# A change to a kernel

A Trainium2 kernel in raw Bass. Each change is traced through the code before it is run; then its result is given, and at the end why.

## The kernel

This version passes the check below.

~~~python
import concourse.bass as bass
import numpy as np
from concourse import mybir
from contextlib import ExitStack
P = 128
BATCH = 2048
TILES = BATCH // P
D = 128
TABLES = 26
SLOTS = TABLES + 1
PAD = 32
NG = SLOTS - 1
HALF = SLOTS // 2
PAIRS = SLOTS * (SLOTS - 1) // 2
N1, N2 = 512, 256
C1 = N1 // P
PARTS = 2
ALWAYS = 16
SOMETIMES = 4
HOT = TABLES - ALWAYS
HOT_BASE = HOT - SOMETIMES
FOUR = 4
BLOCKS = P // PAD
TILE_COLUMNS = BLOCKS * (1 + ALWAYS // FOUR)
BOTTOM_SLOT = ALWAYS + SOMETIMES
ROWS = 128
RING = 5
XTILES = 4
WIDE = 2 * P
STAGES = 5
ONEHOTS = 3
BOTTOMS = 6
PIECE_MAX = 4
PAIR = 2
HALF_ROWS = PAIR * PAD
GROUPS_PER_BLOCK = PAD // 4
CHUNKS = [min(P, PAIRS - P * c) for c in range(-(-PAIRS // P))]
GROUPS = TILES // 2
HOTS = [HOT_BASE, HOT, HOT, HOT, HOT_BASE, HOT, HOT, HOT]
FIRST = [sum(HOTS[:n]) for n in range(GROUPS + 1)]
LOOKUPS = [(n, u) for n in range(GROUPS) for u in range(HOTS[n])]
UNITS = []
for _t in range(TILES):
    if HOTS[_t // 2] == HOT_BASE:
        UNITS.append((_t, None))
    UNITS += [(_t, _j) for _j in range(BLOCKS)]
UNITS_OF = {b: [n for n, (t, j) in enumerate(UNITS) if BLOCKS * t + (j or 0) == b] for b in range(TILES * BLOCKS)}
JOBS = [(2 * m, 2 * m + 1) for m in range(GROUPS - 1)] + [(TILES - 2,), (TILES - 1,)]
JOB_OF = {t: (g, tiles.index(t)) for g, tiles in enumerate(JOBS) for t in tiles}
def hot_slot(u):
    return BOTTOM_SLOT + 1 + u if u < HOT_BASE else ALWAYS + u - HOT_BASE
def pieces(chunks):
    count = -(-chunks // PIECE_MAX)
    return [-(-chunks * h // count) for h in range(count + 1)]
def pick(rows):
    order = sorted(range(TABLES), key=lambda f: (rows[f], f))
    return order[:HOT], sorted(order[HOT:])
def features(hot, gathered):
    return [1 + f for f in gathered + hot[HOT_BASE:]] + [0] + [1 + f for f in hot[:HOT_BASE]]
def pair_row(a, b):
    f, g = min(a, b), max(a, b)
    return f * SLOTS - f * (f + 1) // 2 + g - f - 1
def folded_pairs():
    out = []
    for e in range(HALF, HALF + PAIRS):
        r, c = e // NG, e % NG
        if c >= HALF - r:
            out.append((HALF - r, c + 1))
        else:
            out.append((HALF + r, HALF + 1 + r + c))
    return out
def build(nc, table, rows_in, hot_ids, hot_tables, bottom_t, w1, b1, w2, row_vecs, out):
    fp32, fp32r, i16, i32 = mybir.dt.float32, mybir.dt.float32r, mybir.dt.int16, mybir.dt.int32
    ALU = mybir.AluOpType
    ACT = mybir.ActivationFunctionType
    HC = [t.shape[1] // D for t in hot_tables]
    HC_MAX = max(HC)
    PIECE = [pieces(c) for c in HC]
    FIRST_PIECE = [sum(len(p) - 1 for p in PIECE[:u]) for u in range(HOT + 1)]
    PIECE_OF = [(u, h) for u in range(HOT) for h in range(len(PIECE[u]) - 1)]
    ASKED = [(i, u, h) for i, (n, u) in enumerate(LOOKUPS) for h in range(len(PIECE[u]) - 1)]
    ASKED_AT = {(i, h): p for p, (i, u, h) in enumerate(ASKED)}
    PRODUCTS = [[PARTS * sum(HC[:u]) for u in range(h + 1)] for h in HOTS]
    SLICES = BLOCKS * 2
    with ExitStack() as ctx:
        def sb(name, shape, dt=fp32):
            return ctx.enter_context(nc.sbuf_tensor(name, shape, dt))
        def ps(name, shape, dt=fp32):
            return ctx.enter_context(nc.psum_tensor(name, shape, dt))
        def sem(name):
            return ctx.enter_context(nc.semaphore(name))
        ident = sb("ident", [P, P])
        rows_sb = sb("rows_sb", [P, (TILES + 1) * TILE_COLUMNS], i32)
        idx = rows_sb[:, 0:TILES * TILE_COLUMNS]
        X = sb("X", [P, RING, BLOCKS, D])
        XT = sb("XT", [P, XTILES, P, PAD])
        ids_wide = sb("ids_wide", [ROWS, HOT, WIDE], i16)
        row_number = sb("row_number", [P, HC_MAX], i16)
        row_value = sb("row_value", [P, HC_MAX])
        stage_sb = sb("stage_sb", [ROWS, STAGES * PIECE_MAX * D])
        stage = [stage_sb[:, PIECE_MAX * D * s:PIECE_MAX * D * (s + 1)] for s in range(STAGES)]
        tab = [sb(f"tab{u}", [ROWS, PARTS, HC[u] * D], fp32r) for u in range(HOT)]
        onehot = [sb(f"onehot{s}", [ROWS, PIECE_MAX, WIDE], fp32r) for s in range(ONEHOTS)]
        bottomT = sb("bottomT", [P, BOTTOMS, P])
        gram_sb = sb("gram_sb", [P, NG, PAD])
        Z = sb("Z", [P, NG, PAD])
        folded = sb("folded", [P, HALF + 1, NG])
        fill_mask = sb("fill_mask", [P, HALF - 1, HALF - 1])
        w1_sb = sb("w1_sb", [P, len(CHUNKS) + 1, N1])
        w2_sb = sb("w2_sb", [P, C1, N2])
        b1_sb = sb("b1_sb", [P, C1])
        vec_sb = sb("vec_sb", [P, 2, N2])
        h1T = stage_sb[:, 0:C1 * 2 * P].rearrange("p (c s) -> p c s", c=C1)
        zt_at = [C1 * 2 * P + len(CHUNKS) * 2 * P * s for s in range(3)]
        ZT = [stage_sb[:, zt_at[s]:zt_at[s + 1]].rearrange("p (c t s) -> p c t s", t=2, s=P) for s in range(2)]
        h2 = sb("h2", [P, N2])
        y = sb("y", [P, TILES])
        xt_ps = [ps(f"xt_ps{b}", [P, 512]) for b in range(2)]
        gram_ps = ps("gram_ps", [P, 2, 512])
        hot_ps = [ps(f"hot_ps{b}", [P, 512]) for b in range(2)]
        zh_ps = ps("zh_ps", [P, 512])
        h1_ps = ps("h1_ps", [P, 512])
        rows_loaded = sem("rows_loaded")
        idx_ready = sem("idx_ready")
        gathered = [sem(f"gathered{g}") for g in range(RING)]
        ids_low_in = sem("ids_low_in")
        ids_high_in = sem("ids_high_in")
        stage_in = [sem(f"stage_in{s}") for s in range(STAGES)]
        bottom_in = [sem(f"bottom_in{s}") for s in range(BOTTOMS // 2)]
        w1_in = sem("w1_in")
        w2_in = sem("w2_in")
        b1_in = sem("b1_in")
        vecs_in = sem("vecs_in")
        ident_zero = sem("ident_zero")
        ident_ready = sem("ident_ready")
        mask_ones = sem("mask_ones")
        mask_ready = sem("mask_ready")
        rows_counted = sem("rows_counted")
        row_values = sem("row_values")
        pads_zero = sem("pads_zero")
        part0 = sem("part0")
        part1 = sem("part1")
        onehot_ready = sem("onehot_ready")
        piece_used = sem("piece_used")
        hot_full = sem("hot_full")
        hot_placed = sem("hot_placed")
        bottom_placed = sem("bottom_placed")
        xt_full = sem("xt_full")
        xt_moved = [sem(f"xt_moved{b}") for b in range(2)]
        gram_full = sem("gram_full")
        gram_kept = sem("gram_kept")
        z_ready = sem("z_ready")
        folded_high = sem("folded_high")
        folded_all = sem("folded_all")
        zt_full = sem("zt_full")
        zt_moved = sem("zt_moved")
        h1_full = sem("h1_full")
        h1_moved = sem("h1_moved")
        h2_full = sem("h2_full")
        h2_moved = sem("h2_moved")
        prod_done = sem("prod_done")
        y_out = sem("y_out")
        block = ctx.enter_context(nc.Block())
        def wait(eng, s, value):
            if value > 0:
                eng.wait_ge(s, value)
        def zt_bank(t):
            return zh_ps if t < TILES - 1 else xt_ps[0]
        def h1_bank(g, c):
            if g < len(JOBS) - 1:
                return h1_ps[:, 2 * P * (c % 2):2 * P * (c % 2) + P * len(JOBS[g])]
            return (h1_ps, xt_ps[1], hot_ps[0], hot_ps[1])[c][:, 0:P]
        def slice_of(b):
            n = b // SLICES + 1
            if n == GROUPS:
                return n, 0, 0
            return n, PRODUCTS[n][-1] * (b % SLICES) // SLICES, PRODUCTS[n][-1] * (b % SLICES + 1) // SLICES
        def ended(b):
            n, low, high = slice_of(b)
            return [FIRST[n] + u for u in range(HOTS[n % GROUPS]) if low < PRODUCTS[n % GROUPS][u + 1] <= high]
        def pieces_ended(b):
            n, low, high = slice_of(b)
            return [ASKED_AT[FIRST[n] + u, h] for u in range(HOTS[n % GROUPS]) for h in range(len(PIECE[u]) - 1)
                    if low < PRODUCTS[n % GROUPS][u] + PARTS * PIECE[u][h + 1] <= high]
        def is_last(p):
            i, u, h = ASKED[p]
            return h == len(PIECE[u]) - 2
        def wait_bottom(eng, t):
            eng.wait_ge(bottom_in[t // 2 % 3], 16 * (t // BOTTOMS + 1))
        @block.sync
        def _(sp):
            LOW = HOT // 2
            def load_low_ids(n):
                if n > 0:
                    sp.wait_ge(onehot_ready, ASKED_AT[FIRST[n - 1] + LOW, 0])
                sp.dma_start(ids_wide[:, 0:LOW, :], hot_ids[n:n + 1, 0:LOW, :].to_broadcast([ROWS, LOW, WIDE])
                             ).then_inc(ids_low_in, 16)
            def load_high_ids(n):
                wait(sp, onehot_ready, ASKED_AT[FIRST[n], 0])
                sp.dma_start(ids_wide[:, LOW:HOTS[n], :],
                             hot_ids[n:n + 1, LOW:HOTS[n], :].to_broadcast([ROWS, HOTS[n] - LOW, WIDE])
                             ).then_inc(ids_high_in, 16)
            def load_piece(q):
                u, h = PIECE_OF[q]
                begin, end = PIECE[u][h], PIECE[u][h + 1]
                wait(sp, part1, q - STAGES + 1)
                sp.dma_start(stage[q % STAGES][:, 0:D * (end - begin)], hot_tables[u][:, D * begin:D * end]
                             ).then_inc(stage_in[q % STAGES], 16)
            def load_bottom(k):
                slot = k % (BOTTOMS // 2)
                if k >= BOTTOMS // 2:
                    sp.wait_ge(h1_full, C1 * (k - BOTTOMS // 2 + 1))
                    sp.wait_ge(bottom_placed, 2 * (k - BOTTOMS // 2 + 1))
                sp.dma_start(bottomT[:, 2 * slot:2 * slot + 2, :], bottom_t[:, 2 * k:2 * k + 2, :]
                             ).then_inc(bottom_in[slot], 16)
            sp.dma_start(rows_sb[:], rows_in).then_inc(rows_loaded, 16)
            load_piece(0)
            load_low_ids(0)
            for q in range(1, STAGES):
                load_piece(q)
            load_high_ids(0)
            for q in range(STAGES, FIRST_PIECE[HOT_BASE]):
                load_piece(q)
            sp.dma_start(b1_sb[:], b1).then_inc(b1_in, 16)
            load_bottom(0)
            load_low_ids(1)
            for q in range(FIRST_PIECE[HOT_BASE], FIRST_PIECE[HOT_BASE + 1]):
                load_piece(q)
            load_high_ids(1)
            for q in range(FIRST_PIECE[HOT_BASE + 1], FIRST_PIECE[HOT]):
                load_piece(q)
            load_bottom(1)
            load_bottom(2)
            sp.dma_start(w1_sb[:], w1).then_inc(w1_in, 16)
            sp.dma_start(w2_sb[:], w2).then_inc(w2_in, 16)
            sp.dma_start(vec_sb[:], row_vecs.to_broadcast([P, 2, N2])).then_inc(vecs_in, 16)
            for n in range(2, GROUPS):
                load_low_ids(n)
                load_high_ids(n)
                if n >= BOTTOMS // 2:
                    load_bottom(n)
            sp.wait_ge(prod_done, TILES)
            sp.dma_start(out, y[:]).then_inc(y_out, 16)
            sp.wait_ge(y_out, 16)
        @block.gpsimd
        def _(pool):
            pool.memset(ident[:], 0.0).then_inc(ident_zero, 1)
            pool.wait_ge(ident_zero, 1)
            pool.affine_select(out=ident[:], in_=ident[:], compare_op=ALU.not_equal, fill=1.0, base=0,
                               pattern=[[-1, P]], channel_multiplier=1).then_inc(ident_ready, 1)
            pool.iota(row_number[:], pattern=[[ROWS, HC_MAX]], base=0, channel_multiplier=1
                      ).then_inc(rows_counted, 1)
            pool.memset(fill_mask[:], 1.0).then_inc(mask_ones, 1)
            pool.wait_ge(mask_ones, 1)
            pool.affine_select(out=fill_mask[:], in_=fill_mask[:], compare_op=ALU.is_ge, fill=0.0,
                               base=HALF - 2, pattern=[[-1, HALF - 1], [-1, HALF - 1]], channel_multiplier=0
                               ).then_inc(mask_ready, 1)
            pool.wait_ge(idx_ready, 1)
            for n, (t, j) in enumerate(UNITS):
                wait(pool, xt_full, n - RING + 1)
                for k in range(FOUR):
                    column = TILE_COLUMNS * t + (k if j is None else BLOCKS + FOUR * j + k)
                    pool.indirect_dma_start(X[:, n % RING, k, :], None, table,
                                            bass.IndirectOffsetOnAxis(idx[:, column:column + 1], 0)
                                            ).then_inc(gathered[n % RING], 16)
        @block.tensor
        def _(pe):
            def transposes(n):
                pe.wait_ge(gathered[n % RING], 16 * FOUR * (n // RING + 1))
                wait(pe, xt_moved[n % 2], n // 2)
                for k in range(FOUR):
                    mm = pe.transpose(xt_ps[n % 2][:, P * k:P * (k + 1)], X[:, n % RING, k, :], ident[:])
                mm.then_inc(xt_full, 1)
            def gram(b):
                t, j = b // BLOCKS, b % BLOCKS
                for n in UNITS_OF[b]:
                    pe.wait_ge(xt_moved[n % 2], n // 2 + 1)
                if j == 0:
                    pe.wait_ge(hot_placed, FIRST[t // 2 + 1])
                    pe.wait_ge(bottom_placed, t + 1)
                wait(pe, gram_kept, b - 1)
                for k in range(PAD // PAIR):
                    pos, rows, at = PAD * j + PAIR * k, HALF_ROWS * (k % 2), PAIR * NG * (k // 2)
                    pair = XT[:, t % XTILES, pos:pos + PAIR, :]
                    mm = pe.matmul(gram_ps[rows:rows + HALF_ROWS, b % 2, at:at + PAIR * NG],
                                   pair.rearrange("d s f -> d (s f)"), pair[:, :, 1:SLOTS], start=True, stop=True)
                mm.then_inc(gram_full, 1)
            def lookups(n, begin, end):
                for at in range(begin, end):
                    u = sum(1 for p in PRODUCTS[n][1:] if p <= at)
                    i = FIRST[n] + u
                    c, part = (at - PRODUCTS[n][u]) // PARTS, (at - PRODUCTS[n][u]) % PARTS
                    if at == PRODUCTS[n][u]:
                        wait(pe, hot_placed, i - 1)
                    h = sum(1 for begin in PIECE[u][1:] if begin <= c)
                    p = ASKED_AT[i, h]
                    if part == 0 and c == PIECE[u][h]:
                        if n < 2:
                            pe.wait_ge(part0, FIRST_PIECE[u] + h + 1)
                            pe.wait_ge(part1, FIRST_PIECE[u] + h + 1)
                        pe.wait_ge(onehot_ready, p + 1)
                    mm = pe.matmul(hot_ps[i % 2][:, 0:WIDE], tab[u][:, part, D * c:D * (c + 1)],
                                   onehot[p % ONEHOTS][:, c - PIECE[u][h], :],
                                   start=(c == 0 and part == 0), stop=(c == HC[u] - 1 and part == PARTS - 1))
                    if at + 1 == PRODUCTS[n][u + 1]:
                        mm.then_inc(hot_full, 1)
                    elif part == PARTS - 1 and c + 1 == PIECE[u][h + 1]:
                        mm.then_inc(piece_used, 1)
            def lookup_slice(b):
                n, low, high = slice_of(b)
                lookups(n, low, high)
            def z_transposes(t):
                pe.wait_ge(folded_all, t + 1)
                if t < TILES - 1:
                    wait(pe, zt_moved, t)
                    wait(pe, h2_moved, t - 1 if t % 2 == 1 else t - 2)
                else:
                    pe.wait_ge(xt_moved[0], (len(UNITS) + 1) // 2)
                pairs = folded[:].rearrange("p r c -> p (r c)")[:, HALF:HALF + PAIRS]
                for c, k in enumerate(CHUNKS):
                    mm = pe.transpose(zt_bank(t)[0:k, P * c:P * (c + 1)], pairs[:, P * c:P * c + k], ident[:])
                mm.then_inc(zt_full, 1)
            def layer1(g, c):
                tiles = JOBS[g]
                count = len(tiles)
                if c == 0:
                    if g == 0:
                        pe.wait_ge(w1_in, 16)
                    pe.wait_ge(zt_moved, tiles[-1] + 1)
                    wait_bottom(pe, tiles[0])
                if g == len(JOBS) - 1:
                    pe.wait_ge(h1_moved, C1 * g)
                    pe.wait_ge(xt_moved[1], len(UNITS) // 2)
                    pe.wait_ge(hot_placed, len(LOOKUPS))
                elif c % 2 == 0:
                    wait(pe, h1_moved, C1 * g + c)
                bottom = tiles[0] % BOTTOMS
                pe.matmul(h1_bank(g, c), w1_sb[:, len(CHUNKS), P * c:P * (c + 1)],
                          bottomT[:, bottom:bottom + count, :], start=True, stop=False)
                for j, k in enumerate(CHUNKS):
                    mm = pe.matmul(h1_bank(g, c), w1_sb[0:k, j, P * c:P * (c + 1)],
                                   ZT[g % 2][0:k, j, 0:count, :], start=False, stop=(j == len(CHUNKS) - 1))
                mm.then_inc(h1_full, 1)
            def layer2(t):
                g = JOB_OF[t][0]
                if t == 0:
                    pe.wait_ge(w2_in, 16)
                wait(pe, h2_moved, t)
                pe.wait_ge(zt_moved, min(2 * (t // 2) + 3, TILES - 1))
                for c in range(C1):
                    pe.wait_ge(h1_moved, C1 * g + c + 1)
                    mm = pe.matmul(zh_ps[:, 0:N2], h1T[:, c, P * (t % 2):P * (t % 2 + 1)], w2_sb[:, c, :],
                                   start=(c == 0), stop=(c == C1 - 1))
                mm.then_inc(h2_full, 1)
            def mlp(t, j):
                g = t // 2 - 1
                if j == 1 and t > 0:
                    z_transposes(t - 1)
                if t == TILES - 1 and j >= 2:
                    layer1(len(JOBS) - 2, 2 * (j - 2))
                    layer1(len(JOBS) - 2, 2 * (j - 2) + 1)
                if g >= 0:
                    if t % 2 == 0 and j >= 2:
                        layer1(g, j - 2)
                    if t % 2 == 1 and j < 2:
                        layer1(g, j + 2)
                    if t % 2 == 1 and j >= 2:
                        layer2(2 * g + j - 2)
            def step(b):
                for n in UNITS_OF.get(b + 1, []):
                    transposes(n)
                lookup_slice(b)
                gram(b)
                mlp(b // BLOCKS, b % BLOCKS)
            pe.wait_ge(ident_ready, 1)
            pe.wait_ge(pads_zero, 2)
            for u in range(HOT_BASE):
                lookups(0, PRODUCTS[0][u], PRODUCTS[0][u + 1])
                if u == 3:
                    for n in UNITS_OF[0]:
                        transposes(n)
            for b in range(TILES * BLOCKS):
                step(b)
            z_transposes(TILES - 1)
            layer2(TILES - 2)
            for c in range(C1):
                layer1(len(JOBS) - 1, c)
            layer2(TILES - 1)
        def move_xt(eng, copy, n):
            t, j = UNITS[n]
            b = n % 2
            eng.wait_ge(xt_full, n + 1)
            if j is None:
                wait(eng, gram_full, BLOCKS * (t - XTILES + 1))
                copy(XT[:, t % XTILES, :, ALWAYS:ALWAYS + SOMETIMES],
                     xt_ps[b][:].rearrange("d (s f) -> d s f", f=FOUR)).then_inc(xt_moved[b], 1)
            else:
                wait(eng, gram_full, BLOCKS * (t - XTILES) + j + 1)
                copy(XT[:, t % XTILES, PAD * j:PAD * (j + 1), 0:ALWAYS].rearrange("d s (k f) -> d s k f", f=FOUR),
                     xt_ps[b][:].rearrange("d (k s f) -> d s k f", s=PAD, f=FOUR)).then_inc(xt_moved[b], 1)
        def keep_gram(eng, copy, b, quadrants):
            t, j = b // BLOCKS, b % BLOCKS
            eng.wait_ge(gram_full, b + 1)
            wait(eng, z_ready, t)
            for q in quadrants:
                rows = slice(PAD * q, PAD * (q + 1))
                mine = slice(NG * (q % PAIR), NG * (q % PAIR + 1))
                kept = copy(gram_sb[rows, :, GROUPS_PER_BLOCK * j:GROUPS_PER_BLOCK * (j + 1)].rearrange("p n g -> p g n"),
                            gram_ps[rows, b % 2, 0:GROUPS_PER_BLOCK * PAIR * NG
                                    ].rearrange("p (g n) -> p g n", n=PAIR * NG)[:, :, mine])
            kept.then_inc(gram_kept, 1)
        @block.vector
        def _(dve):
            def moves(b):
                for n in UNITS_OF.get(b, []):
                    if n % 2 == 1:
                        move_xt(dve, nc.vector.tensor_copy, n)
            def one_hot(p):
                if p >= len(ASKED):
                    return
                i, u, h = ASKED[p]
                n = LOOKUPS[i][0]
                if u == 0 and h == 0:
                    dve.wait_ge(ids_low_in, 16 * (n + 1))
                if u == HOT // 2 and h == 0:
                    dve.wait_ge(ids_high_in, 16 * (n + 1))
                before = p - ONEHOTS
                if before >= 0 and is_last(before):
                    dve.wait_ge(hot_full, ASKED[before][0] + 1)
                elif before >= 0:
                    dve.wait_ge(piece_used, sum(1 for k in range(before + 1) if not is_last(k)))
                for c in range(PIECE[u][h], PIECE[u][h + 1]):
                    compared = dve.tensor_scalar(onehot[p % ONEHOTS][:, c - PIECE[u][h], :], ids_wide[:, u, :],
                                                 row_value[:, c:c + 1], None, ALU.is_equal)
                compared.then_inc(onehot_ready, 1)
            def z_transpose(t):
                dve.wait_ge(gram_kept, BLOCKS * (t + 1) + (1 if t == TILES - 1 else 0))
                wait(dve, folded_all, t)
                dve.transpose(Z[:].rearrange("p n m -> p (n m)"), gram_sb[:].rearrange("p n g -> p (n g)")
                              ).then_inc(z_ready, 1)
            def fold(t):
                dve.wait_ge(z_ready, t + 1)
                wait(dve, zt_full, t)
                dve.tensor_copy(folded[:], Z[:, :, HALF::-1].rearrange("p g f -> p f g")).then_inc(folded_high, 1)
                dve.wait_ge(folded_high, t + 1)
                first = PAD * (HALF - 1) + HALF + 1 + PAD + 1
                low = Z[:].rearrange("p g f -> p (g f)")[:, first:first + (PAD + 1) * (HALF - 1)]
                dve.copy_predicated(folded[:, 1:HALF, 0:HALF - 1], fill_mask[:].bitcast(i32),
                                    low.rearrange("p (r c) -> p r c", c=PAD + 1)[:, :, 0:HALF - 1]
                                    ).then_inc(folded_all, 1)
            def move_zt(t):
                g, at = JOB_OF[t]
                dve.wait_ge(zt_full, t + 1)
                wait(dve, h1_full, C1 * (g - 1))
                dve.tensor_copy(ZT[g % 2][:, :, at, :],
                                zt_bank(t)[:, 0:len(CHUNKS) * P].rearrange("p (c s) -> p c s", s=P)).then_inc(zt_moved, 1)
            def layer3(t):
                if t == 0:
                    dve.wait_ge(vecs_in, 16)
                dve.wait_ge(h2_full, t + 1)
                wait(dve, prod_done, t)
                dve.tensor_tensor(h2[:], zh_ps[:, 0:N2], vec_sb[:, 0, :], ALU.add).then_inc(h2_moved, 1)
                dve.wait_ge(h2_moved, t + 1)
                dve.scalar_tensor_tensor(h2[:], h2[:], 0.0, vec_sb[:, 1, :], ALU.max, ALU.mult,
                                         accum_out=y[:, t:t + 1]).then_inc(prod_done, 1)
            def split_second(q):
                u, h = PIECE_OF[q]
                at = slice(D * PIECE[u][h], D * PIECE[u][h + 1])
                dve.wait_ge(part0, q + 1)
                dve.tensor_tensor(tab[u][:, 1, at], stage[q % STAGES][:, 0:at.stop - at.start], tab[u][:, 0, at],
                                  ALU.subtract).then_inc(part1, 1)
            def step(b):
                t, j = b // BLOCKS, b % BLOCKS
                if j == 0 and t > 0:
                    z_transpose(t - 1)
                if j == 2 and t > 0:
                    move_zt(t - 1)
                moves(b + 1)
                for p in pieces_ended(b):
                    one_hot(p + ONEHOTS)
                if j == 0 and t > 0:
                    fold(t - 1)
                if b < SOMETIMES:
                    u = HOT_BASE + b
                    for q in range(FIRST_PIECE[u], FIRST_PIECE[u + 1]):
                        split_second(q)
                if t >= 3 and t % 2 == 1 and j == 3:
                    layer3(t - 3)
                if t >= 4 and t % 2 == 0 and j == 0:
                    layer3(t - 3)
            dve.wait_ge(rows_loaded, 16)
            chunks = idx.rearrange("p (t c) -> p t c", t=TILES)
            starts = rows_sb[:, TILES * TILE_COLUMNS:].rearrange("p (t c) -> p t c", t=1)
            dve.tensor_tensor(chunks, chunks, starts.to_broadcast([P, TILES, TILE_COLUMNS]), ALU.add
                              ).then_inc(idx_ready, 1)
            dve.memset(XT[:, :, :, SLOTS:PAD], 0.0).then_inc(pads_zero, 1)
            dve.memset(zh_ps[:], 0.0).then_inc(pads_zero, 1)
            dve.wait_ge(rows_counted, 1)
            dve.tensor_copy(row_value[:], row_number[:]).then_inc(row_values, 1)
            dve.wait_ge(row_values, 1)
            for q in range(FIRST_PIECE[HOT_BASE]):
                split_second(q)
                one_hot(q)
            dve.wait_ge(mask_ready, 1)
            moves(0)
            for p in range(FIRST_PIECE[HOT_BASE], FIRST_PIECE[HOT_BASE] + ONEHOTS):
                one_hot(p)
            for b in range(TILES * BLOCKS):
                step(b)
            keep_gram(dve, nc.vector.tensor_copy, TILES * BLOCKS - 1, (2, 3))
            z_transpose(TILES - 1)
            fold(TILES - 1)
            layer3(TILES - 3)
            move_zt(TILES - 1)
            layer3(TILES - 2)
            layer3(TILES - 1)
        @block.scalar
        def _(act):
            def moves(b):
                for n in UNITS_OF.get(b, []):
                    if n % 2 == 0:
                        move_xt(act, nc.scalar.copy, n)
            def place_hot(i):
                n, u = LOOKUPS[i]
                at = 2 * n % XTILES
                act.wait_ge(hot_full, i + 1)
                wait(act, gram_full, 2 * BLOCKS * (n - 1))
                act.copy(XT[:, at:at + 2, :, hot_slot(u)], hot_ps[i % 2][:, 0:WIDE].rearrange("d (t s) -> d t s", t=2)
                         ).then_inc(hot_placed, 1)
            def place_bottom(t):
                if t == TILES:
                    return
                wait(act, gram_full, BLOCKS * (t - XTILES + 1))
                wait_bottom(act, t)
                act.copy(XT[:, t % XTILES, :, BOTTOM_SLOT].rearrange("d (g q) -> d g q", q=4),
                         bottomT[:, t % BOTTOMS, :].rearrange("d (q g) -> d g q", q=4)).then_inc(bottom_placed, 1)
            def relu(g, c):
                tiles = JOBS[g]
                act.wait_ge(h1_full, C1 * g + (c + 1 if g == len(JOBS) - 1 else c - c % 2 + 2))
                if c == 0:
                    wait(act, h2_full, tiles[0] if len(tiles) == 2 else tiles[0] - 1)
                if g == 0 and c == 0:
                    act.wait_ge(part1, FIRST_PIECE[HOT])
                at = P * (tiles[0] % 2)
                act.activation(h1T[:, c, at:at + P * len(tiles)], h1_bank(g, c), ACT.Relu,
                               bias=b1_sb[:, c:c + 1]).then_inc(h1_moved, 1)
            def split_first(q):
                u, h = PIECE_OF[q]
                at = slice(D * PIECE[u][h], D * PIECE[u][h + 1])
                act.wait_ge(stage_in[q % STAGES], 16 * (q // STAGES + 1))
                act.copy(tab[u][:, 0, at], stage[q % STAGES][:, 0:at.stop - at.start]).then_inc(part0, 1)
            def relus(t, j):
                g = t // 2 - 1
                if g >= 0 and t % 2 == 1 and j == 0:
                    relu(g, 0)
                    relu(g, 1)
                if g >= 0 and t % 2 == 1 and j == 2:
                    relu(g, 2)
                    relu(g, 3)
            def step(b):
                t, j = b // BLOCKS, b % BLOCKS
                relus(t, j)
                moves(b + 1)
                for i in ended(b):
                    place_hot(i)
                if j == 2:
                    place_bottom(t + 1)
                if b < SOMETIMES:
                    u = HOT_BASE + b
                    for q in range(FIRST_PIECE[u], FIRST_PIECE[u + 1]):
                        split_first(q)
                keep_gram(act, nc.scalar.copy, b, (0, 1) if b == TILES * BLOCKS - 1 else (0, 1, 2, 3))
                if t == TILES - 1 and j >= 2:
                    relu(len(JOBS) - 2, 2 * (j - 2))
                    relu(len(JOBS) - 2, 2 * (j - 2) + 1)
            for u in range(HOT_BASE):
                for q in range(FIRST_PIECE[u], FIRST_PIECE[u + 1]):
                    split_first(q)
                if u > 0:
                    place_hot(u - 1)
            moves(0)
            place_hot(HOT_BASE - 1)
            act.wait_ge(b1_in, 16)
            place_bottom(0)
            for b in range(TILES * BLOCKS):
                step(b)
            for c in range(C1):
                relu(len(JOBS) - 1, c)
def kernel(**inputs):
    import numpy as _np
    import concourse.bacc as _bacc
    from concourse import mybir as _mybir
    from concourse.bass_utils import run_bass_kernel_spmd as _run
    tables = [_np.asarray(inputs[f"tbl_{f}"]) for f in range(TABLES)]
    hot, rest = pick([t.shape[0] for t in tables])
    ids = _np.asarray(inputs["ids"])
    pos = _np.arange(P)
    lane = PAD * (pos % 4) + pos // 4
    sample = lane[None, :] * TILES + _np.arange(TILES)[:, None]
    listed = rest + hot[HOT_BASE:]
    starts = _np.cumsum([0] + [tables[f].shape[0] for f in listed])[:-1].astype(_np.int32)
    wanted = ids[sample][:, :, listed].reshape(TILES, BLOCKS, PAD, TILE_COLUMNS // BLOCKS, FOUR)
    always = wanted[:, :, :, :-1].transpose(2, 4, 0, 1, 3).reshape(P, TILES, ALWAYS)
    extra = wanted[:, :, :, -1].transpose(2, 3, 0, 1).reshape(P, TILES, BLOCKS)
    columns = _np.concatenate([extra, always], axis=2).reshape(P, TILES * TILE_COLUMNS)
    lists = starts.reshape(TILE_COLUMNS // BLOCKS, FOUR).T
    lists = _np.concatenate([_np.repeat(lists[:, -1:], BLOCKS, axis=1), _np.tile(lists[:, :-1], (1, BLOCKS))], axis=1)
    starts = _np.tile(lists, (PAD, 1))
    hot_ids = ids[sample][:, :, hot].reshape(GROUPS, WIDE, HOT).transpose(0, 2, 1).astype(_np.int16)
    feature = features(hot, rest)
    pairs = [pair_row(feature[a], feature[b]) for a, b in folded_pairs()]
    order = pairs + [0] * (P * len(CHUNKS) - PAIRS) + [PAIRS + d for d in range(D)]
    w1 = _np.asarray(inputs["W_top1"])[order].reshape(len(CHUNKS) + 1, P, N1).transpose(1, 0, 2)
    host = {
        "table": _np.concatenate([tables[f] for f in listed], axis=0),
        "rows": _np.concatenate([columns, starts], axis=1),
        "hot_ids": hot_ids,
        "bottom_t": _np.asarray(inputs["r_bottom_output"]).reshape(P, TILES, D).transpose(2, 1, 0),
        "w1": w1,
        "b1": _np.asarray(inputs["b_top1"]).reshape(C1, P).T,
        "w2": _np.asarray(inputs["W_top2"]).reshape(C1, P, N2).transpose(1, 0, 2),
        "vecs": _np.stack([_np.asarray(inputs["b_top2"]), _np.asarray(inputs["W_top3"])[:, 0]])[None],
    }
    for u, f in enumerate(hot):
        padded = _np.pad(tables[f], ((0, -tables[f].shape[0] % ROWS), (0, 0)))
        host[f"hot{u}"] = padded.reshape(-1, ROWS, D).transpose(1, 0, 2).reshape(ROWS, -1)
    nc = _bacc.Bacc("TRN2", target_bir_lowering=False, num_devices=1, dynamic_dma_scratch_size=4096)
    arrays, dram = {}, {}
    for name, a in host.items():
        a = _np.ascontiguousarray(a)
        arrays[f"in_{name}_dram"] = a
        dram[name] = nc.dram_tensor(f"in_{name}_dram", a.shape, _mybir.dt.from_np(a.dtype), kind="ExternalInput").ap()
    out = nc.dram_tensor("out_0_dram", (P, TILES), _mybir.dt.float32, kind="ExternalOutput").ap()
    build(nc, dram["table"], dram["rows"], dram["hot_ids"], [dram[f"hot{u}"] for u in range(HOT)],
          dram["bottom_t"], dram["w1"], dram["b1"], dram["w2"], dram["vecs"], out)
    r = _run(nc, [arrays], core_ids=[0])
    return _np.asarray(r.results[0]["out_0_dram"]).reshape(BATCH, 1)
~~~

## The check

Each version is built for the chip and then run in the instruction-level simulator with its race detector on. The run must end, and the outputs must be finite and agree with the reference within bounds. A version can fail by a data race, a semaphore race, a deadlock, NaN or inf, wrong values, a read of memory that it has not written, or a refusal by the build. The simulator fills memory that was never written with NaN and refuses most reads of bytes that still belong to an earlier tile.

## Change 1, to the kernel above

~~~diff
--- before.py
+++ after.py
@@ -24,16 +24,15 @@
 TILE_COLUMNS = BLOCKS * (1 + ALWAYS // FOUR)
 BOTTOM_SLOT = ALWAYS + SOMETIMES
 ROWS = 128
-RING = 5
+RING = 7
 XTILES = 4
 WIDE = 2 * P
 STAGES = 5
-ONEHOTS = 3
+ONEHOTS = 5
 BOTTOMS = 6
 PIECE_MAX = 4
-PAIR = 2
-HALF_ROWS = PAIR * PAD
-GROUPS_PER_BLOCK = PAD // 4
+RUNS = 2
+GROUPS_PER_BANK = 16
 CHUNKS = [min(P, PAIRS - P * c) for c in range(-(-PAIRS // P))]
 GROUPS = TILES // 2
 HOTS = [HOT_BASE, HOT, HOT, HOT, HOT_BASE, HOT, HOT, HOT]
@@ -81,7 +80,7 @@
     ASKED = [(i, u, h) for i, (n, u) in enumerate(LOOKUPS) for h in range(len(PIECE[u]) - 1)]
     ASKED_AT = {(i, h): p for p, (i, u, h) in enumerate(ASKED)}
     PRODUCTS = [[PARTS * sum(HC[:u]) for u in range(h + 1)] for h in HOTS]
-    SLICES = BLOCKS * 2
+    SLICES = RUNS * BLOCKS * 2
     with ExitStack() as ctx:
         def sb(name, shape, dt=fp32):
             return ctx.enter_context(nc.sbuf_tensor(name, shape, dt))
@@ -93,7 +92,7 @@
         rows_sb = sb("rows_sb", [P, (TILES + 1) * TILE_COLUMNS], i32)
         idx = rows_sb[:, 0:TILES * TILE_COLUMNS]
         X = sb("X", [P, RING, BLOCKS, D])
-        XT = sb("XT", [P, XTILES, P, PAD])
+        XT = sb("XT", [P, XTILES, P, SLOTS])
         ids_wide = sb("ids_wide", [ROWS, HOT, WIDE], i16)
         row_number = sb("row_number", [P, HC_MAX], i16)
         row_value = sb("row_value", [P, HC_MAX])
@@ -102,7 +101,6 @@
         tab = [sb(f"tab{u}", [ROWS, PARTS, HC[u] * D], fp32r) for u in range(HOT)]
         onehot = [sb(f"onehot{s}", [ROWS, PIECE_MAX, WIDE], fp32r) for s in range(ONEHOTS)]
         bottomT = sb("bottomT", [P, BOTTOMS, P])
-        gram_sb = sb("gram_sb", [P, NG, PAD])
         Z = sb("Z", [P, NG, PAD])
         folded = sb("folded", [P, HALF + 1, NG])
         fill_mask = sb("fill_mask", [P, HALF - 1, HALF - 1])
@@ -115,10 +113,11 @@
         ZT = [stage_sb[:, zt_at[s]:zt_at[s + 1]].rearrange("p (c t s) -> p c t s", t=2, s=P) for s in range(2)]
         h2 = sb("h2", [P, N2])
         y = sb("y", [P, TILES])
-        xt_ps = [ps(f"xt_ps{b}", [P, 512]) for b in range(2)]
+        xt_ps = ps("xt_ps", [P, 512])
         gram_ps = ps("gram_ps", [P, 2, 512])
         hot_ps = [ps(f"hot_ps{b}", [P, 512]) for b in range(2)]
-        zh_ps = ps("zh_ps", [P, 512])
+        zt_ps = ps("zt_ps", [P, 512])
+        h2_ps = ps("h2_ps", [P, 512])
         h1_ps = ps("h1_ps", [P, 512])
         rows_loaded = sem("rows_loaded")
         idx_ready = sem("idx_ready")
@@ -146,9 +145,8 @@
         hot_placed = sem("hot_placed")
         bottom_placed = sem("bottom_placed")
         xt_full = sem("xt_full")
-        xt_moved = [sem(f"xt_moved{b}") for b in range(2)]
+        xt_moved = sem("xt_moved")
         gram_full = sem("gram_full")
-        gram_kept = sem("gram_kept")
         z_ready = sem("z_ready")
         folded_high = sem("folded_high")
         folded_all = sem("folded_all")
@@ -164,17 +162,16 @@
         def wait(eng, s, value):
             if value > 0:
                 eng.wait_ge(s, value)
-        def zt_bank(t):
-            return zh_ps if t < TILES - 1 else xt_ps[0]
         def h1_bank(g, c):
             if g < len(JOBS) - 1:
                 return h1_ps[:, 2 * P * (c % 2):2 * P * (c % 2) + P * len(JOBS[g])]
-            return (h1_ps, xt_ps[1], hot_ps[0], hot_ps[1])[c][:, 0:P]
-        def slice_of(b):
-            n = b // SLICES + 1
+            return (h1_ps, xt_ps, hot_ps[0], hot_ps[1])[c][:, 0:P]
+        def slice_of(b, begin=0, end=RUNS):
+            n = b // (2 * BLOCKS) + 1
             if n == GROUPS:
                 return n, 0, 0
-            return n, PRODUCTS[n][-1] * (b % SLICES) // SLICES, PRODUCTS[n][-1] * (b % SLICES + 1) // SLICES
+            at = RUNS * (b % (2 * BLOCKS))
+            return n, PRODUCTS[n][-1] * (at + begin) // SLICES, PRODUCTS[n][-1] * (at + end) // SLICES
         def ended(b):
             n, low, high = slice_of(b)
             return [FIRST[n] + u for u in range(HOTS[n % GROUPS]) if low < PRODUCTS[n % GROUPS][u + 1] <= high]
@@ -267,24 +264,27 @@
         def _(pe):
             def transposes(n):
                 pe.wait_ge(gathered[n % RING], 16 * FOUR * (n // RING + 1))
-                wait(pe, xt_moved[n % 2], n // 2)
+                wait(pe, xt_moved, n)
                 for k in range(FOUR):
-                    mm = pe.transpose(xt_ps[n % 2][:, P * k:P * (k + 1)], X[:, n % RING, k, :], ident[:])
+                    mm = pe.transpose(xt_ps[:, P * k:P * (k + 1)], X[:, n % RING, k, :], ident[:])
                 mm.then_inc(xt_full, 1)
-            def gram(b):
+            def gram(b, run):
                 t, j = b // BLOCKS, b % BLOCKS
-                for n in UNITS_OF[b]:
-                    pe.wait_ge(xt_moved[n % 2], n // 2 + 1)
-                if j == 0:
-                    pe.wait_ge(hot_placed, FIRST[t // 2 + 1])
-                    pe.wait_ge(bottom_placed, t + 1)
-                wait(pe, gram_kept, b - 1)
-                for k in range(PAD // PAIR):
-                    pos, rows, at = PAD * j + PAIR * k, HALF_ROWS * (k % 2), PAIR * NG * (k // 2)
-                    pair = XT[:, t % XTILES, pos:pos + PAIR, :]
-                    mm = pe.matmul(gram_ps[rows:rows + HALF_ROWS, b % 2, at:at + PAIR * NG],
-                                   pair.rearrange("d s f -> d (s f)"), pair[:, :, 1:SLOTS], start=True, stop=True)
-                mm.then_inc(gram_full, 1)
+                if run == 0:
+                    pe.wait_ge(xt_moved, UNITS_OF[b][-1] + 1)
+                    if j == 0:
+                        pe.wait_ge(hot_placed, FIRST[t // 2 + 1])
+                        pe.wait_ge(bottom_placed, t + 1)
+                        wait(pe, z_ready, t)
+                count = PAD // RUNS
+                for pos in range(PAD * j + count * run, PAD * j + count * (run + 1)):
+                    group, q = pos // 4, pos % 4
+                    at = NG * (group % GROUPS_PER_BANK)
+                    sample = XT[:, t % XTILES, pos, :]
+                    mm = pe.matmul(gram_ps[PAD * q:PAD * q + NG, group // GROUPS_PER_BANK, at:at + NG],
+                                   sample[:, 0:NG], sample[:, 1:SLOTS], start=True, stop=True)
+                if run == RUNS - 1:
+                    mm.then_inc(gram_full, 1)
             def lookups(n, begin, end):
                 for at in range(begin, end):
                     u = sum(1 for p in PRODUCTS[n][1:] if p <= at)
@@ -306,19 +306,15 @@
                         mm.then_inc(hot_full, 1)
                     elif part == PARTS - 1 and c + 1 == PIECE[u][h + 1]:
                         mm.then_inc(piece_used, 1)
-            def lookup_slice(b):
-                n, low, high = slice_of(b)
+            def lookup_run(b, run):
+                n, low, high = slice_of(b, run, run + 1)
                 lookups(n, low, high)
             def z_transposes(t):
                 pe.wait_ge(folded_all, t + 1)
-                if t < TILES - 1:
-                    wait(pe, zt_moved, t)
-                    wait(pe, h2_moved, t - 1 if t % 2 == 1 else t - 2)
-                else:
-                    pe.wait_ge(xt_moved[0], (len(UNITS) + 1) // 2)
+                wait(pe, zt_moved, t)
                 pairs = folded[:].rearrange("p r c -> p (r c)")[:, HALF:HALF + PAIRS]
                 for c, k in enumerate(CHUNKS):
-                    mm = pe.transpose(zt_bank(t)[0:k, P * c:P * (c + 1)], pairs[:, P * c:P * c + k], ident[:])
+                    mm = pe.transpose(zt_ps[0:k, P * c:P * (c + 1)], pairs[:, P * c:P * c + k], ident[:])
                 mm.then_inc(zt_full, 1)
             def layer1(g, c):
                 tiles = JOBS[g]
@@ -330,7 +326,7 @@
                     wait_bottom(pe, tiles[0])
                 if g == len(JOBS) - 1:
                     pe.wait_ge(h1_moved, C1 * g)
-                    pe.wait_ge(xt_moved[1], len(UNITS) // 2)
+                    pe.wait_ge(xt_moved, len(UNITS))
                     pe.wait_ge(hot_placed, len(LOOKUPS))
                 elif c % 2 == 0:
                     wait(pe, h1_moved, C1 * g + c)
@@ -346,10 +342,9 @@
                 if t == 0:
                     pe.wait_ge(w2_in, 16)
                 wait(pe, h2_moved, t)
-                pe.wait_ge(zt_moved, min(2 * (t // 2) + 3, TILES - 1))
                 for c in range(C1):
                     pe.wait_ge(h1_moved, C1 * g + c + 1)
-                    mm = pe.matmul(zh_ps[:, 0:N2], h1T[:, c, P * (t % 2):P * (t % 2 + 1)], w2_sb[:, c, :],
+                    mm = pe.matmul(h2_ps[:, 0:N2], h1T[:, c, P * (t % 2):P * (t % 2 + 1)], w2_sb[:, c, :],
                                    start=(c == 0), stop=(c == C1 - 1))
                 mm.then_inc(h2_full, 1)
             def mlp(t, j):
@@ -367,10 +362,15 @@
                     if t % 2 == 1 and j >= 2:
                         layer2(2 * g + j - 2)
             def step(b):
-                for n in UNITS_OF.get(b + 1, []):
+                for n in UNITS_OF.get(b + 1, [])[:-1]:
                     transposes(n)
-                lookup_slice(b)
-                gram(b)
+                lookup_run(b, 0)
+                for n in UNITS_OF.get(b + 1, [])[-1:]:
+                    transposes(n)
+                gram(b, 0)
+                for run in range(1, RUNS):
+                    lookup_run(b, run)
+                    gram(b, run)
                 mlp(b // BLOCKS, b % BLOCKS)
             pe.wait_ge(ident_ready, 1)
             pe.wait_ge(pads_zero, 2)
@@ -388,33 +388,17 @@
             layer2(TILES - 1)
         def move_xt(eng, copy, n):
             t, j = UNITS[n]
-            b = n % 2
             eng.wait_ge(xt_full, n + 1)
             if j is None:
                 wait(eng, gram_full, BLOCKS * (t - XTILES + 1))
                 copy(XT[:, t % XTILES, :, ALWAYS:ALWAYS + SOMETIMES],
-                     xt_ps[b][:].rearrange("d (s f) -> d s f", f=FOUR)).then_inc(xt_moved[b], 1)
+                     xt_ps[:].rearrange("d (s f) -> d s f", f=FOUR)).then_inc(xt_moved, 1)
             else:
                 wait(eng, gram_full, BLOCKS * (t - XTILES) + j + 1)
                 copy(XT[:, t % XTILES, PAD * j:PAD * (j + 1), 0:ALWAYS].rearrange("d s (k f) -> d s k f", f=FOUR),
-                     xt_ps[b][:].rearrange("d (k s f) -> d s k f", s=PAD, f=FOUR)).then_inc(xt_moved[b], 1)
-        def keep_gram(eng, copy, b, quadrants):
-            t, j = b // BLOCKS, b % BLOCKS
-            eng.wait_ge(gram_full, b + 1)
-            wait(eng, z_ready, t)
-            for q in quadrants:
-                rows = slice(PAD * q, PAD * (q + 1))
-                mine = slice(NG * (q % PAIR), NG * (q % PAIR + 1))
-                kept = copy(gram_sb[rows, :, GROUPS_PER_BLOCK * j:GROUPS_PER_BLOCK * (j + 1)].rearrange("p n g -> p g n"),
-                            gram_ps[rows, b % 2, 0:GROUPS_PER_BLOCK * PAIR * NG
-                                    ].rearrange("p (g n) -> p g n", n=PAIR * NG)[:, :, mine])
-            kept.then_inc(gram_kept, 1)
+                     xt_ps[:].rearrange("d (k s f) -> d s k f", s=PAD, f=FOUR)).then_inc(xt_moved, 1)
         @block.vector
         def _(dve):
-            def moves(b):
-                for n in UNITS_OF.get(b, []):
-                    if n % 2 == 1:
-                        move_xt(dve, nc.vector.tensor_copy, n)
             def one_hot(p):
                 if p >= len(ASKED):
                     return
@@ -434,9 +418,10 @@
                                                  row_value[:, c:c + 1], None, ALU.is_equal)
                 compared.then_inc(onehot_ready, 1)
             def z_transpose(t):
-                dve.wait_ge(gram_kept, BLOCKS * (t + 1) + (1 if t == TILES - 1 else 0))
+                dve.wait_ge(gram_full, BLOCKS * (t + 1))
                 wait(dve, folded_all, t)
-                dve.transpose(Z[:].rearrange("p n m -> p (n m)"), gram_sb[:].rearrange("p n g -> p (n g)")
+                dve.transpose(Z[:].rearrange("p g (b m) -> p g b m", b=2),
+                              gram_ps[:, :, 0:NG * GROUPS_PER_BANK].rearrange("p b (m g) -> p g b m", g=NG)
                               ).then_inc(z_ready, 1)
             def fold(t):
                 dve.wait_ge(z_ready, t + 1)
@@ -453,13 +438,13 @@
                 dve.wait_ge(zt_full, t + 1)
                 wait(dve, h1_full, C1 * (g - 1))
                 dve.tensor_copy(ZT[g % 2][:, :, at, :],
-                                zt_bank(t)[:, 0:len(CHUNKS) * P].rearrange("p (c s) -> p c s", s=P)).then_inc(zt_moved, 1)
+                                zt_ps[:, 0:len(CHUNKS) * P].rearrange("p (c s) -> p c s", s=P)).then_inc(zt_moved, 1)
             def layer3(t):
                 if t == 0:
                     dve.wait_ge(vecs_in, 16)
                 dve.wait_ge(h2_full, t + 1)
                 wait(dve, prod_done, t)
-                dve.tensor_tensor(h2[:], zh_ps[:, 0:N2], vec_sb[:, 0, :], ALU.add).then_inc(h2_moved, 1)
+                dve.tensor_tensor(h2[:], h2_ps[:, 0:N2], vec_sb[:, 0, :], ALU.add).then_inc(h2_moved, 1)
                 dve.wait_ge(h2_moved, t + 1)
                 dve.scalar_tensor_tensor(h2[:], h2[:], 0.0, vec_sb[:, 1, :], ALU.max, ALU.mult,
                                          accum_out=y[:, t:t + 1]).then_inc(prod_done, 1)
@@ -475,7 +460,6 @@
                     z_transpose(t - 1)
                 if j == 2 and t > 0:
                     move_zt(t - 1)
-                moves(b + 1)
                 for p in pieces_ended(b):
                     one_hot(p + ONEHOTS)
                 if j == 0 and t > 0:
@@ -493,8 +477,8 @@
             starts = rows_sb[:, TILES * TILE_COLUMNS:].rearrange("p (t c) -> p t c", t=1)
             dve.tensor_tensor(chunks, chunks, starts.to_broadcast([P, TILES, TILE_COLUMNS]), ALU.add
                               ).then_inc(idx_ready, 1)
-            dve.memset(XT[:, :, :, SLOTS:PAD], 0.0).then_inc(pads_zero, 1)
-            dve.memset(zh_ps[:], 0.0).then_inc(pads_zero, 1)
+            dve.memset(gram_ps[:], 0.0).then_inc(pads_zero, 1)
+            dve.memset(zt_ps[:], 0.0).then_inc(pads_zero, 1)
             dve.wait_ge(rows_counted, 1)
             dve.tensor_copy(row_value[:], row_number[:]).then_inc(row_values, 1)
             dve.wait_ge(row_values, 1)
@@ -502,12 +486,10 @@
                 split_second(q)
                 one_hot(q)
             dve.wait_ge(mask_ready, 1)
-            moves(0)
             for p in range(FIRST_PIECE[HOT_BASE], FIRST_PIECE[HOT_BASE] + ONEHOTS):
                 one_hot(p)
             for b in range(TILES * BLOCKS):
                 step(b)
-            keep_gram(dve, nc.vector.tensor_copy, TILES * BLOCKS - 1, (2, 3))
             z_transpose(TILES - 1)
             fold(TILES - 1)
             layer3(TILES - 3)
@@ -518,8 +500,7 @@
         def _(act):
             def moves(b):
                 for n in UNITS_OF.get(b, []):
-                    if n % 2 == 0:
-                        move_xt(act, nc.scalar.copy, n)
+                    move_xt(act, nc.scalar.copy, n)
             def place_hot(i):
                 n, u = LOOKUPS[i]
                 at = 2 * n % XTILES
@@ -569,7 +550,6 @@
                     u = HOT_BASE + b
                     for q in range(FIRST_PIECE[u], FIRST_PIECE[u + 1]):
                         split_first(q)
-                keep_gram(act, nc.scalar.copy, b, (0, 1) if b == TILES * BLOCKS - 1 else (0, 1, 2, 3))
                 if t == TILES - 1 and j >= 2:
                     relu(len(JOBS) - 2, 2 * (j - 2))
                     relu(len(JOBS) - 2, 2 * (j - 2) + 1)
~~~

### Trace

1. Hunks in order.
   - Constants: RING 7, ONEHOTS 5, PAIR constants out, RUNS = 2 and GROUPS_PER_BANK = 16 in.
   - SLICES becomes 16.
   - XT's last axis goes from 32 to 27, and `gram_sb` goes.
   - PSUM: one `xt_ps`, with `zh_ps` split into `zt_ps` and `h2_ps`.
   - Semaphores: one `xt_moved`, no `gram_kept`.
   - `h1_bank` and `slice_of` are rewritten.
   - PE: `transposes`, `gram` by run and by sample, `lookup_run`, waits in `z_transposes`, `layer1` and `layer2`, and the order in `step`.
   - `move_xt` uses one bank and `keep_gram` goes.
   - DVE loses `moves`; `z_transpose` reads PSUM; memsets now cover `gram_ps` and `zt_ps`.
   - ACT moves every unit.

2. Space. XT falls by 4·128·5·4 = 10240 bytes and `gram_sb` frees 3328. X grows by 2·2048 = 4096 and the one-hots by 2·4096 = 8192. The net is 1280 bytes less per partition. PSUM banks: xt 1, gram 2, hot 2, zt 1, h2 1, h1 1 = 8, which fits.

3. Gram output operands. `gram_ps[PAD * q:PAD * q + NG, ...]` starts at partition 0, 32, 64 or 96, with M = 26 and N = 26. The last column is 26·15+26 = 416 ≤ 512. K is 128, so no row tiles differ, and column tiles may share a bank. These operands are legal.

4. Gram hand-over to DVE. `z_transpose(t)` waits `gram_full` ≥ 4(t+1), and the next tile's first gram waits `wait(pe, z_ready, t)`. For t = 1, PE writes only after z_ready 1. PE matmuls complete in order, so `gram_full` covers all earlier ones. Neither bank collides. Rows 26..31 of each quadrant come from `dve.memset(gram_ps[:], 0.0)`, ordered by `pads_zero` ≥ 2, so nothing is read unwritten.

5. Transpose layout. The input order is g, b, m with 26·2·16 elements. Each 32-wide block g holds group = 16b+m, so partition 32q+group of Z gets `Z[., g, f]`. The sample is pos = 4·group+q, which matches the host's `lane`. One DVE read spans two PSUM banks, and the Trainium skill's advanced-details page allows one instruction to read several. It does not say whether the 32x32 transpose takes three free dims; nothing printed refuses it.

6. Is every f that `fold` reads still produced? `first` = 32·12+14+33 = 431, which is g = 13, f = 15. Entry (r, c) is g = 13+r, f = 15+r+c, and the mask keeps 11−r−c ≥ 0, so f reaches 26. `folded_pairs` agrees: at r = 1, c = 11 it names (14, 26). The stationary operand is now `sample[:, 0:NG]`, features 0..25, so row 26 stays at the memset zero. The old stationary operand was all 32 columns and did include 26. Twelve pairs, (14,26) to (25,26), become 0. This is a finite wrong-value fault, if the run gets that far.

7. Gathers. Pool waits `xt_full` ≥ n−6 before rewriting slot n % 7, and `gathered[n % RING]` counts 64 per use, waited as 64·(n//7+1). Slot 0 at n = 7 waits xt_full 1, meaning unit 0 has been transposed. This is ordered.

8. Single transpose bank. `transposes(n)` now has `wait(pe, xt_moved, n)`, and the only increments are in `move_xt`, called only from ACT's `moves`. Can PE reach a second unit before ACT can move the first?
   - UNITS starts (0, None), (0, 0), since HOTS[0] is HOT_BASE. `UNITS_OF[0]` = [0, 1].
   - The PE prologue, unchanged, is `for u in range(HOT_BASE)`: lookups for u, and `if u == 3:` transposes of units 0 and 1.
   - Trip u = 0..3: hot_full reaches 4. Lookup 3 waits hot_placed 2, which ACT supplies. `transposes(0)` waits for nothing on `xt_moved`, and xt_full becomes 1. `transposes(1)` waits `xt_moved` ≥ 1.

9. The ACT side of the same moment. Its prologue is `for u in range(HOT_BASE)`: `split_first`, then `place_hot(u - 1)` for u > 0. Trip u = 4 runs `place_hot(3)`, waiting hot_full 4, which is met. Trip u = 5 runs `place_hot(4)` with `act.wait_ge(hot_full, i + 1)`, that is, 5. `moves(0)` stands only after this loop.

10. Who raises hot_full to 5? The last matmul of lookup u = 4, which PE issues after `transposes(1)`. So PE waits on xt_moved 1, which needs ACT's `moves(0)`; ACT waits on hot_full 5, which needs PE. Each queue is in program order, and a blocked wait holds everything behind it. The cycle closes whatever the table sizes or timing. Formerly `wait(pe, xt_moved[n % 2], n // 2)` gave 0 for n = 1 and bank 1 was free, so there was no wait.

11. Could DVE free it? Its `moves` is removed and it never touches `xt_moved`. It stalls in turn on one-hot reuse or on later steps. Pool and SP do not increment it either.

12. Main loop order. `transposes` of the last unit now follow `lookup_run(b, 0)`, while ACT's `moves(b + 1)` precede `place_hot` for slice b. If two lookups end inside run 0 and a third begins, another cycle forms. That depends on HC, which is not printed, so it stays only possible.

13. Other banks. `h1_bank` reuses `xt_ps` after `xt_moved` ≥ len(UNITS), and the hot banks after `hot_placed`. `zt_ps` is guarded by `zt_moved`, and `h2_ps` by `h2_moved`. The dropped `zt_moved` wait in `layer2` guarded a shared bank that no longer exists. All are ordered.

14. Weighing. The prologue cycle of steps 8 to 10 is certain on every schedule and comes before any gram. The missing row 26 would give wrong outputs but is never reached, and the cycle of step 12 is conditional and later. The forecast is a hang in the prologue, with PE at unit 1's transpose and ACT at the fifth placement.

Verdict before the run: it deadlocks (chance of passing: 2 in 100).

### Result

The version deadlocked.

~~~text
DeadlockException: Deadlock detected!
simulate(): machine quiescent with 29 timeline(s) still parked — deadlock:
  core 0 I-1143: parked on SemWait { wait: SyncWait { sync_type: semaphore, id: 138, ant_name: Some("xt_moved"), wait_mode: sem_ge_imm, wait_value: Some(1), wait_reg: None }, receive_overhead_ns: 29 }
  core 0 I-264: parked on SemWait { wait: SyncWait { sync_type: semaphore, id: 137, ant_name: Some("xt_full"), wait_mode: sem_ge_imm, wait_value: Some(2), wait_reg: None }, receive_overhead_ns: 8 }
  core 0 I-5725: parked on SemWait { wait: SyncWait { sync_type: semaphore, id: 133, ant_name: Some("piece_used"), wait_mode: sem_ge_imm, wait_value: Some(5), wait_reg: None }, receive_overhead_ns: 7 }
[cut]
~~~

## Trying a fix

Steps 8 to 10 found it: `xt_moved` ≥ 1 is PE at unit 1; `xt_full` ≥ 2 is Pool at n = 8; `piece_used` ≥ 5 is DVE; the rest is cut. Unit 1 must follow the prologue's lookups. Step 6's missing row 26 is mended too.

~~~diff
--- before.py
+++ after.py
@@ -282,6 +282,6 @@
                     at = NG * (group % GROUPS_PER_BANK)
                     sample = XT[:, t % XTILES, pos, :]
-                    mm = pe.matmul(gram_ps[PAD * q:PAD * q + NG, group // GROUPS_PER_BANK, at:at + NG],
-                                   sample[:, 0:NG], sample[:, 1:SLOTS], start=True, stop=True)
+                    mm = pe.matmul(gram_ps[PAD * q:PAD * q + SLOTS, group // GROUPS_PER_BANK, at:at + NG],
+                                   sample[:, 0:SLOTS], sample[:, 1:SLOTS], start=True, stop=True)
                 if run == RUNS - 1:
                     mm.then_inc(gram_full, 1)
@@ -378,6 +378,7 @@
                 lookups(0, PRODUCTS[0][u], PRODUCTS[0][u + 1])
                 if u == 3:
-                    for n in UNITS_OF[0]:
-                        transposes(n)
+                    transposes(UNITS_OF[0][0])
+            for n in UNITS_OF[0][1:]:
+                transposes(n)
             for b in range(TILES * BLOCKS):
                 step(b)
~~~

PE now issues lookups 4 and 5 before it waits for unit 0's move, so ACT leaves its loop and reaches `moves(0)`. Gram rows 0 to 26 fit in each quadrant and supply the twelve missing pairs; space is unchanged. The remaining risk is step 12: two short lookups ending in run 0 before a third starts would close another cycle. Eight pieces in the first four tables make that less likely, not impossible. Chance of passing: 77 in 100.

The patched version passed the check.

The pass confirms that the start-up cycle is gone and that outputs agree; it tests neither hunk alone, and the patched version was not run on a chip. "Unit 1 must follow the prologue's lookups" is too strong: `moves(0)` inside ACT's loop, after `place_hot(3)`, is another place to mend. The patch cures the fault and gives up only unit 1's transposes ahead of lookups 4 and 5.

## Why change 1 failed

Each engine's program blocks at an unmet wait and holds all that stands behind it. Before the change unit 1 had its own bank, so `n // 2` = 0 meant no wait, and DVE's own `moves(0)` moved it. For the second fault, a gram row exists only for a feature in the stationary operand, and `fold` reads rows up to 26. A chip would hang too (not run); the Trainium skill's page on debugging hangs lists unsatisfiable semaphore waits as a cause.

The trace in hindsight. The forecast of a hang was right. Steps 8 to 10 decided it, and they hold. ACT's own wait is not in the printed lines; it may have stood earlier in its loop, but still before `moves(0)`. Step 11's stall on one-hot reuse is confirmed by DVE's printed wait.

Step 6's second fault recounts correctly: twelve pairs would have read row 26, which stays zero. No run shows it by itself; the patched version removes it. Step 12 rested on unprinted sizes; the patched version keeps that order in `step` and passes, so no such cycle arises at the tested sizes. Step 5's doubt about the transpose read did not stop the patched version, which settles nothing about the chip.

To carry over. When two PSUM banks with separate semaphores become one, the second fill gains a wait on the first drain. Walk the programs of both engines, start-up code and loop bodies alike, and check that the first drain is issued before any wait on work queued behind the second fill.
